# A change to a kernel

A Trainium2 kernel in raw Bass for eight cores. Each change is traced through the code before it is run; then its result is given, and at the end why.

## The inputs

From the reference program:

~~~python
kernel_name = 'mk_flamingo_gated_d2_seqx_r8_ea9c28'
~~~

The reference program's inputs, by name, type and shape, before any split over the cores:

~~~text
x: float32 [4, 256, 256]
ctx_1024: float32 [4, 256, 128]
g_xattn: float32 [2]
g_ffn: float32 [2]
L0_xattn_in_proj_w: float32 [256, 128]
L0_xattn_conv_w: float32 [256, 4]
L0_xattn_conv_b: float32 [256]
L0_xattn_x_proj_w: float32 [40, 256]
L0_xattn_dt_proj_w: float32 [256, 8]
L0_xattn_dt_proj_b: float32 [256]
L0_xattn_A_log: float32 [256, 16]
L0_xattn_D: float32 [256]
L0_ffn_gate_w: float32 [14, 256]
L0_ffn_cls_w: float32 [14, 256]
L0_ffn_extra_scale: float32 [14]
L0_ffn_extra_bias: float32 [14]
L0_ffn_wg: float32 [14, 176, 256]
L0_ffn_wu: float32 [14, 176, 256]
L0_ffn_wd: float32 [14, 256, 176]
L0_ffn_sg: float32 [352, 256]
L0_ffn_su: float32 [352, 256]
L0_ffn_sd: float32 [256, 352]
L1_xattn_in_proj_w: float32 [256, 128]
L1_xattn_conv_w: float32 [256, 1, 4]
L1_xattn_conv_b: float32 [256]
L1_xattn_x_proj_w: float32 [40, 256]
L1_xattn_dt_proj_w: float32 [256, 8]
L1_xattn_dt_proj_b: float32 [256]
L1_xattn_A_log: float32 [256, 16]
L1_xattn_D: float32 [256]
L1_ffn_router_w: float32 [16, 256]
L1_ffn_router_bias: float32 [16]
L1_ffn_Wu: float32 [16, 256, 128]
L1_ffn_Wg: float32 [16, 256, 128]
L1_ffn_Wd: float32 [16, 128, 256]
L1_ffn_Su: float32 [1, 256, 256]
L1_ffn_Sg: float32 [1, 256, 256]
L1_ffn_Sd: float32 [1, 256, 256]
~~~

## The kernel

This version passes the check below. Parts that the changes do not touch are left out, as marked.

~~~python
from contextlib import ExitStack
import concourse.bass as bass
from concourse import mybir
import numpy as np
F32 = mybir.dt.float32
BF16 = mybir.dt.bfloat16
F32R = mybir.dt.float32r
U32 = mybir.dt.uint32
ALU = mybir.AluOpType
ACT = mybir.ActivationFunctionType
AX_X = mybir.AxisListType.X
P = 128
CORES = 8
NB = 4
L = 256
D = 256
DCTX = 128
NH = D // P
OWN = L // NH
NS = 16
DR = 8
TAPS = 4
PAD = TAPS - 1
NQ = NS // 2
UNITS = 2 * NQ
GRP = 32
EXPERTS = (14, 16)
INTER = (176, 128)
SHARED = (352, 256)
PIECE = 256
HIDDEN = tuple(EXPERTS[y] * INTER[y] + SHARED[y] for y in range(2))
NP = tuple(HIDDEN[y] // PIECE for y in range(2))
WIDE = NH * 2 * PIECE
EPS = 1e-5
GU_BANKS = 3
STATES = 5
Z_NORM, X_NORM, NORMS = (0, 4), (2, 6), 7
HALF_NORMS = (Z_NORM[1], Z_NORM[1] + 1)
RW = (2 * EXPERTS[0], EXPERTS[1])
TOKENS = (NH, 1)
FFN = [(0, j, t) for j in range(NP[0] - 2) for t in range(NH)]
FFN += [(0, j, t) for t in range(NH) for j in range(NP[0] - 2, NP[0])]
FFN += [(1, j, 0) for j in range(NP[1])]
FIRST = (0, NP[0] * NH)
def columns(parts):
    out, at = {}, 0
    for name, n in parts:
        out[name] = (at, at + n)
        at += n
    return out, at
CONV, CONVCOLS = columns((("w_in", D), ("conv", NH * (TAPS + 1))))
PK, PKCOLS = columns((("D", NH), ("A_log", NH * NS), ("xp", NH * P), ("w_dt", D)))
CONST, CONSTCOLS = columns((("ident", P), ("iota", NS), ("router0", NH * RW[0]), ("router1", NH * RW[1])))
ROW, ROWCOLS = columns((("gates", 4), ("keep", NH), ("scale0", EXPERTS[0]), ("bias0", EXPERTS[0]),
                        ("bias1", EXPERTS[1])))
LAST_UNIT = NQ - 1
HIDDEN_LAG, TURN_LAG, DOWN_LAG = (0, 1), (2, 3), (3, 4)
HIDDEN_AT = {0: (0,), 1: (), 2: (), 3: (1,), 4: (2,), 5: (3, 4)}
GATE_UNIT = 2
LATE_AT = {0: "dt", 2: "dt_exp", 4: "z_norm"}
TURNED_AT = ({20: (18, 19), 21: (20,), 22: (21,)}, {})
DOWN_AT = ({21: (18, 19), 22: (20, 21)}, {11: (7, 8)})
HIDS = 3
EARLY_PLACES = 6
DOWN_SPLITS = [(1, j) for j in range(NP[1])]
SPLIT_LAG, EARLY_DOWNS, DOWN_SLOTS = 2, 4, (7, 11, 15, 20)
SCAN_STEP = 3
DOWN_PLACES = 6
def splits_before(i):
    return sum(1 for y, j, _ in FFN[:i] if (y, j) in DOWN_SPLITS)
def segments(y, j):
    out, f = [], j * PIECE
    while f < (j + 1) * PIECE:
        if f < SHARED[y]:
            e, end = EXPERTS[y], SHARED[y]
        else:
            e = (f - SHARED[y]) // INTER[y]
            end = SHARED[y] + (e + 1) * INTER[y]
        end = min(end, (j + 1) * PIECE)
        out.append((f - j * PIECE, end - j * PIECE, e))
        f = end
    return out
def order():
    o = []
    o.extend([("brep", 0), ("brep", 1), ("crep", 0), ("decay", 0), ("prep", 1), ("bmul", 0)])
    for g in range(NQ):
        o.append(("ccopy", g))
        if g + 1 < NQ:
            o.extend([("decay", g + 1), ("bmul", g + 1)])
        if g in LATE_AT and LATE_AT[g] != "dt":
            o.append((LATE_AT[g], 1))
        o.append(("scan", g))
        if g == GATE_UNIT:
            o.append(("factors", 0))
        if g + 2 < NQ:
            o.append(("brep", g + 2))
        if LATE_AT.get(g) == "dt":
            o.append(("dt", 1))
        o.append(("cmul", g))
        if g + 1 < NQ:
            o.append(("crep", g + 1))
        if g >= 1:
            o.append(("sum", g - 1))
    o.extend([("late", 0), ("sum", NQ - 1)])
    o.extend([("gate", 0), ("rest", 1), ("turn_y", 0), ("renorm", 0), ("turn_x", 0), ("x_parts", 0)])
    o.append(("skip", 1))
    slots, reps, creps = {}, {}, {}
    for p in range(NQ):
        k = SCAN_STEP + 2 * p
        reps[k] = [("brep", NQ + p)]
        creps[k + 1] = [("crep", NQ + p), ("ccopy", NQ + p)]
        for h in range(NH):
            slots.setdefault(k + h, []).extend([("half_decay", (NQ + p, h)), ("half_scan", (NQ + p, h))])
        slots.setdefault(k + 2, []).append(("cmul", NQ + p))
    for j in range(NP[1]):
        slots.setdefault(TOKENS[0] * j + SPLIT_LAG, []).extend([("hi", (1, j)), ("lo", (1, j))])
    for j in range(EARLY_DOWNS):
        slots.setdefault(DOWN_SLOTS[j], []).extend([("down_hi", (1, j)), ("down_lo", (1, j))])
    def ffn(y):
        n = NP[y] * TOKENS[y]
        def turn(steps):
            for m in steps:
                if 0 <= m < n:
                    o.extend([("turn_hid", FIRST[y] + m), ("hid_out", FIRST[y] + m)])
        def low(steps):
            o.extend([("hid_low", FIRST[y] + m) for m in steps if 0 <= m < n and FFN[FIRST[y] + m][:2] in DOWN_SPLITS])
        for k in range(max(DOWN_AT[y]) + 1):
            i = FIRST[y] + k
# ... lines 129 to 131 left out
            if k < n:
                if y == 0:
                    o.extend(creps.get(k, []))
                o.append(("gate_up", i))
                if y == 0:
                    o.extend(reps.get(k, []))
            elif y == 0:
                o.append(("x_first", 0))
# ... lines 140 to 181 left out
    return o
def wait(eng, sem, value):
    if value > 0:
        eng.wait_ge(sem, value)
def build(nc, x_in, ctx_in, conv_in, pack_in, wide_in, down_in, row_in, const_in, sel_in, out):
    with ExitStack() as stack:
        def sb(name, shape, dt=F32, on=stack):
            return on.enter_context(nc.sbuf_tensor(name, shape, dt))
        def ps(name, cols=512, on=stack):
            return on.enter_context(nc.psum_tensor(name, [P, cols], F32))
        def sem(name):
            return stack.enter_context(nc.semaphore(name))
# ... lines 194 to 211 left out
            sp_w = sb("sp_w", [P, 2, NH * L], on=softplus)
            sp_ln = sb("sp_ln", [P, 2, NH * L], on=softplus)
            sp_q = sb("sp_q", [P, 2, NH * L], on=softplus)
        assert DOWN_PLACES * 2 * D == 3 * 2 * NH * L
        down_hi = sb("down_hi", [P, DOWN_PLACES, 2 * D], F32R)
        du = sb("du", [P, 2, NH, L])
        skip = sb("skip", [P, 2, NH, L])
        state = sb("state", [P, STATES, NH * 2 * L])
        c_now = sb("c_now", [P, 2, 2 * L])
        acc = sb("acc", [P, NH, 2, OWN])
        acc_sum = sb("acc_sum", [P, NH, OWN])
        stat = sb("stat", [P, NORMS, 6])
        mv = sb("mv", [P, NORMS, 2])
        rstd = sb("rstd", [P, NORMS])
        minus_half = sb("minus_half", [P, 1])
        normed = sb("normed", [P, NH, D])
        z_shift = sb("z_shift", [P, 2, NH])
        z_normed = sb("z_normed", [P, NH, D])
        z_silu = sb("z_silu", [P, NH, L])
# ... lines 231 to 272 left out
        ps_b = ps("ps_b")
# ... lines 274 to 311 left out
        sp_part = sem("sp_part")
        delta_begun = sem("delta_begun")
        delta_ready = sem("delta_ready")
        du_ready = sem("du_ready")
        skip_ready = sem("skip_ready")
        brep_psum = sem("brep_psum")
        crep_psum = sem("crep_psum")
        c_copied = sem("c_copied")
        dbu_done = sem("dbu_done")
        decay_ready = sem("decay_ready")
        scan_done = sem("scan_done")
        weighted_by_pool = sem("weighted_by_pool")
        weighted_by_vector = sem("weighted_by_vector")
        scan_half = sem("scan_half")
        summed = sem("summed")
        acc_done = sem("acc_done")
        acc_pair = sem("acc_pair")
        acc_whole = sem("acc_whole")
        stat_done = sem("stat_done")
# ... lines 331 to 370 left out
        def pk(y, name):
            a, b = PK[name]
            return pack[y][:, a:b]
        def conv_col(y, name):
            a, b = CONV[name]
            return conv_w[y][:, a:b]
        def const_of(name):
            a, b = CONST[name]
            return const[:, a:b]
        def row_of(name):
            a, b = ROW[name]
            return row[:, a:b]
        ident, iota, keep = const_of("ident"), const_of("iota"), row_of("keep")
        router_w = [const_of(f"router{y}").rearrange("p (d n) -> p d n", d=NH) for y in range(2)]
        def flat(a):
            return a.rearrange("p a b -> p (a b)")
        def in_bank(y, h):
            return (ps_gu[0], ps_gu[1], ps_gu[2], ps_b)[2 * y + h]
        def proj_bank(y):
            return (ps_x, ps_out[0])[y]
        def logits_bank(y):
            return (ps_x, ps_out[1])[y]
        def dt_bank(y):
            return (ps_t, ps_out[0])[y]
        def gu_bank(i):
            return ps_gu[i % GU_BANKS] if i < FIRST[1] else (*ps_gu, ps_b)[(i - FIRST[1]) % (GU_BANKS + 1)]
        def gu_before(i):
            return i - GU_BANKS if i < FIRST[1] + GU_BANKS else i - GU_BANKS - 1
        def b_bank(g):
            return (ps_b, ps_x)[g % 2] if g < NQ else ps_b
        def c_bank(g):
            return ps_out[1][:, 0:2 * L] if g < NQ else ps_t[:, 2 * OWN:4 * OWN]
        def halves_done(g, h):
            return NQ + NH * (g - NQ) + h
        def turn_bank(t):
            return (ps_x, ps_t)[t]
        def turned(t):
            return turn_bank(t)[:, 0:D].rearrange("p (d n) -> p d n", d=NH)
        def hid_bank(i):
            return ps_x if FFN[i][:2] in DOWN_SPLITS and i % 2 else ps_t
        def hid_before(i):
            return next((m for m in reversed(range(i)) if hid_bank(m) is hid_bank(i)), None)
        def pool_weighted(g):
            return g + 1 if g < LAST_UNIT - 1 else g + 2
        def wait_weighted(eng, g):
            eng.wait_ge(weighted_by_pool, pool_weighted(g))
            if g == LAST_UNIT:
                eng.wait_ge(weighted_by_vector, 1)
        def state_read(g):
            return (summed, g + 1) if g < NQ else (acc_done, g - NQ + 1)
        def halve_conv(eng, ops, y):
            eng.wait_ge(conv_s[y], 16)
            ops.tensor_scalar(flat(conv_half[:, y]), conv_col(y, "conv"), 0.5, None, ALU.mult).then_inc(conv_halved[y], 1)
        def softplus_rest(eng, ops, y):
            eng.wait_ge(sp_round, y + 1)
            ops.tensor_tensor(sp_q[:, y], sp_w[:, y], sp_q[:, y], ALU.subtract).then_inc(sp_rest, 1)
        def less_high(eng, ops, y):
            eng.wait_ge(b_high, y + 1)
            eng.wait_ge(proj_copied, y + 1)
            ops.tensor_tensor(rest[2 * GRP:, y], rest[2 * GRP:, y], bstack[2 * GRP:, y], ALU.subtract).then_inc(b_rest, 1)
        def less_mid(eng, ops, y):
            eng.wait_ge(b_mid, y + 1)
            ops.tensor_tensor(bstack[3 * GRP:, y], rest[3 * GRP:, y], bstack[3 * GRP:, y],
                              ALU.subtract).then_inc(b_split, 1)
        def softplus_parts(y):
            return [slice(h * L, (h + 1) * L) for h in range(NH)] if y == 0 else [slice(0, NH * L)]
        def unit(g):
            return state[:, g % STATES].rearrange("p (h i l) -> p h i l", h=NH, i=2)
        def cmul(eng, ops, g, halves):
            c = c_now[:, g % 2].rearrange("p (i l) -> p i l", i=2).unsqueeze(1)
            eng.wait_ge(c_copied, g + 1)
            if g == LAST_UNIT:
                eng.wait_ge(scan_half, 1)
            else:
                eng.wait_ge(scan_done, g + 1)
            states = unit(g)[:, halves]
            return ops.tensor_tensor(states, states, c.broadcast_to([P, halves.stop - halves.start, 2, L]), ALU.mult)
# ... lines 448 to 450 left out
        def _(sp):
            def load(to, src, signal):
                sp.dma_start(to, src).then_inc(signal, 16)
            def raw(y, j):
                load(wide_raw[:, j, 1 - y], wide_in[y][j], raw_s[y][j])
            def down(y, j):
                load(down_w[:, j], down_in[y][j], down_s[j])
# ... lines 458 to 486 left out
            sp.wait_ge(stored, 16)
        @block.gpsimd
        def _(pool):
            nc.gpsimd.memset(idle[:], 0.0).then_inc(idle_set, 1)
            nc.gpsimd.memset(xdt[:], 1.0)
            nc.gpsimd.memset(ones[:], 1.0)
            nc.gpsimd.memset(minus_half[:], -0.5)
            for y in range(2):
                ins = nc.gpsimd.memset(cw[y][:, :, EXPERTS[y]:EXPERTS[y] + 1], 0.5)
            ins.then_inc(const_set, 1)
            def lo(j):
                pool.wait_ge(wide_hi_done, j + 1)
                nc.gpsimd.tensor_tensor(wide_hl[:, j, 0], wide_raw[:, j, 0], wide_hl[:, j, 1].bitcast(F32),
                                        ALU.subtract).then_inc(wide_lo_done, 1)
            def low_down(y, j):
                n = DOWN_SPLITS.index((y, j))
                pool.wait_ge(down_hi_done, n + 1)
                nc.gpsimd.tensor_tensor(down_lo[:, j], down_w[:, j], down_hi[:, n % DOWN_PLACES].bitcast(F32),
                                        ALU.subtract).then_inc(down_lo_done, 1)
            def weigh_u(y):
                pool.wait_ge(pack_s[y], 16)
                pool.wait_ge(u_ready, NH * (y + 1))
                for h in range(NH):
                    ins = nc.gpsimd.tensor_scalar(skip[:, y, h], u[:, y, h], pk(y, "D")[:, h:h + 1], None, ALU.mult)
                ins.then_inc(skip_ready, 1)
            def inverse_std(n):
                pool.wait_ge(eps_done, n + 1)
                nc.gpsimd.tensor_tensor(rstd[:, n:n + 1], rstd[:, n:n + 1], minus_half[:], ALU.pow).then_inc(rstd_done, 1)
            pool.wait_ge(const_set, 1)
            halve_conv(pool, nc.gpsimd, 1)
            less_high(pool, nc.gpsimd, 0)
            less_mid(pool, nc.gpsimd, 0)
            pool.wait_ge(du_ready, 1)
            pool.wait_ge(b_split, 1)
            weigh_u(0)
            for t in range(NH):
                inverse_std(Z_NORM[0] + t)
            def cmul_own(g):
                own = unit(g)[:, :, :, OWN:L]
                c = c_now[:, g % 2, 0:2 * OWN].rearrange("p (i l) -> p i l", i=2)
                pool.wait_ge(c_copied, g + 1)
                pool.wait_ge(scan_done, halves_done(g + 1, 0))
                ins = nc.gpsimd.tensor_tensor(acc[:] if g == NQ else own, own,
                                              c.unsqueeze(1).broadcast_to([P, NH, 2, OWN]), ALU.mult)
                ins.then_inc(weighted_by_pool, 1)
                wait_weighted(pool, g)
                if g == NQ:
                    pool.sem_inc(acc_done, 1)
                else:
                    pool.wait_ge(acc_done, g - NQ)
                    nc.gpsimd.tensor_tensor(acc[:], acc[:], own, ALU.add).then_inc(acc_done, 1)
            for what, arg in steps:
                if what == "cmul":
                    if arg < NQ:
                        whole = slice(0, NH)
                        parts = {LAST_UNIT - 1: (slice(0, 1), slice(1, NH)), LAST_UNIT: (slice(0, 1),)}.get(arg, (whole,))
                        for part in parts:
                            cmul(pool, nc.gpsimd, arg, part).then_inc(weighted_by_pool, 1)
                    else:
                        cmul_own(arg)
                elif what == "rest":
                    softplus_rest(pool, nc.gpsimd, arg)
                elif what == "skip":
                    weigh_u(arg)
# ... lines 551 to 554 left out
                elif what == "renorm":
                    for t in range(TOKENS[arg]):
                        inverse_std(X_NORM[arg] + t)
                elif what == "z_own":
                    for t in range(NH):
                        inverse_std(Z_NORM[1] + t)
        @block.scalar
        def _(act):
            def copy(to, src):
                return nc.scalar.activation(to, src, ACT.Identity)
            def hi(j):
                act.wait_ge(raw_s[1][j], 16)
                act.wait_ge(gu_psum, NH * (j + 1))
                copy(wide_hl[:, j, 1], wide_raw[:, j, 0]).then_inc(wide_hi_done, 1)
            def high_down(y, j):
                act.wait_ge(down_s[j], 16 * (y + 1))
                n = DOWN_SPLITS.index((y, j))
                if n < DOWN_PLACES:
                    act.wait_ge(du_ready, 2)
                else:
                    before = DOWN_SPLITS[n - DOWN_PLACES]
                    act.wait_ge(down_done, max(i for i, step in enumerate(FFN) if step[:2] == before) + 1)
                copy(down_hi[:, n % DOWN_PLACES], down_w[:, j]).then_inc(down_hi_done, 1)
            def first_tap(y):
                act.wait_ge(conv_halved[y], 1)
                for h in range(NH):
                    act.wait_ge(proj_psum, NH * y + h + 1)
                    nc.scalar.activation(xc[:, y, h], in_bank(y, h)[:, PAD:PAD + L], ACT.Identity,
                                         bias=conv_half[:, y, h, TAPS:TAPS + 1],
                                         scale=conv_half[:, y, h, PAD:PAD + 1]).then_inc(tap_begun, 1)
            def conv_out(y):
                for h in range(NH):
                    act.wait_ge(tap_done[h], PAD * (y + 1))
                    nc.scalar.activation(v_th[:, y, h * L:(h + 1) * L], xc[:, y, h], ACT.Tanh).then_inc(conv_tanh, 1)
            def proj_out(y):
                act.wait_ge(xdbl_psum, y + 1)
                act.wait_ge(const_set, 1)
                copy(xdt[0:DR, y], proj_bank(y)[0:DR, 0:L]).then_inc(xdt_ready, 1)
                copy(bstack[:, y], proj_bank(y)[:, 0:L]).then_inc(b_high, 1)
                copy(rest[2 * GRP:, y], proj_bank(y)[2 * GRP:, 0:L]).then_inc(proj_copied, 1)
            def dt_in(y):
                act.wait_ge(dt_psum, y + 1)
                nc.scalar.activation(sp_w[:, y], dt_bank(y)[:], ACT.Abs).then_inc(dt_abs, 1)
            def dt_exp_of(y):
                act.wait_ge(dt_abs, y + 1)
                nc.scalar.activation(sp_w[:, y], sp_w[:, y], ACT.Exp, scale=-1.0).then_inc(dt_exp, 1)
            def dt_log(y):
                act.wait_ge(dt_exp, y + 1)
                for part in softplus_parts(y):
                    nc.scalar.activation(sp_ln[:, y, part], sp_w[:, y, part], ACT.Ln,
                                         bias=ones[:, 0:1]).then_inc(dt_ln, 1)
# ... lines 606 to 608 left out
            def a_out(y):
                act.wait_ge(pack_s[y], 16)
                nc.scalar.activation(a_neg[:, y], pk(y, "A_log"), ACT.Exp).then_inc(a_exp, 1)
# ... lines 612 to 622 left out
            def half_decays(g, h):
                act.wait_ge(delta_ready, 2)
                act.wait_ge(a_ready, 2)
                act.wait_ge(edge_set, 3)
                act.wait_ge(scan_done, halves_done(g, h))
                for i in range(2):
                    n = h * NS + 2 * (g - NQ) + i
                    ins = nc.scalar.activation(ps_x[:, i * L + 1:(i + 1) * L], delta[:, 1, h, 1:L], ACT.Exp,
                                               scale=a_neg[:, 1, n:n + 1])
                ins.then_inc(decay_ready, 1)
            def decays(g):
                act.wait_ge(delta_ready, 1)
                act.wait_ge(a_ready, 1)
                if g == 0:
                    act.wait_ge(edge_set, 2)
                wait(act, scan_done, g - 1)
                for h in range(NH):
                    for i in range(2):
                        o, n = (h * 2 + i) * L, h * NS + 2 * g + i
                        ins = nc.scalar.activation(ps_decay[g % 2][:, o + 1:o + L], delta[:, 0, h, 1:L], ACT.Exp,
                                                   scale=a_neg[:, 0, n:n + 1])
                ins.then_inc(decay_ready, 1)
            for what, arg in steps:
                if what == "ccopy":
                    cols = 2 * L if arg < NQ else 2 * OWN
                    act.wait_ge(crep_psum, arg + 1)
                    if arg >= 2:
                        wait_weighted(act, arg - 2)
                    copy(c_now[:, arg % 2, 0:cols], c_bank(arg)).then_inc(c_copied, 1)
                elif what == "decay":
                    decays(arg)
                elif what == "half_decay":
                    half_decays(*arg)
                elif what == "hi":
                    hi(arg[1])
                elif what == "down_hi":
                    high_down(*arg)
                elif what == "prep":
                    a_out(1)
                    proj_out(1)
# ... lines 663 to 668 left out
                elif what == "dt":
                    dt_in(1)
                    copy(sp_w[:, 0], dt_bank(1)[:]).then_inc(dt_taken, 1)
                elif what == "dt_exp":
                    dt_exp_of(1)
# ... lines 674 to 694 left out
                elif what == "x_parts":
                    if arg:
                        act.wait_ge(xn_psum, NH + 1)
                        copy(xn_hi[:, :, 0:OWN], turned(0)).then_inc(xn_hi_ready, 1)
                        act.wait_ge(xn_lo_ready, 1)
                    for t in range(TOKENS[arg]):
                        act.wait_ge(xn_psum, NH * arg + t + 1)
                        copy(xn_next[:, :, t * P:(t + 1) * P], turned(t)).then_inc(xn_next_ready, 1)
                elif what == "scores":
                    if arg == 0:
# ... lines 705 to 712 left out
                elif what == "tanh":
                    act.wait_ge(gu_psum, arg + 1)
                    wait(act, hid_done, arg + 1 - HIDS)
                    nc.scalar.activation(th[:, arg % HIDS], gu_bank(arg)[:, 0:PIECE], ACT.Tanh,
                                         scale=0.5).then_inc(tanh_done, 1)
                elif what == "hid_out":
                    act.wait_ge(hid_psum, arg + 1)
                    wait(act, down_done, arg - 1)
                    to = hid_hi if FFN[arg][:2] in DOWN_SPLITS else hid_t
                    copy(flat(to[:, arg % 2]), hid_bank(arg)[:, 0:2 * P]).then_inc(hid_t_ready, 1)
        @block.tensor
        def _(pe):
            def in_proj(y):
                pe.wait_ge(conv_s[y], 16)
                pe.wait_ge(ctx_s[y], 16)
                for h in range(NH):
                    pe.matmul(in_bank(y, h)[:, 0:L + PAD], conv_col(y, "w_in")[:, h * P:(h + 1) * P], ctx_t[:, y],
                              start=True, stop=True).then_inc(proj_psum, 1)
            def proj(y):
                pe.wait_ge(pack_s[y], 16)
                for h in range(NH):
                    pe.wait_ge(u_ready, NH * y + h + 1)
                    mm = pe.matmul(proj_bank(y)[:, 0:L], pk(y, "xp")[:, h * P:(h + 1) * P], u[:, y, h],
                                   start=(h == 0), stop=(h == 1))
                mm.then_inc(xdbl_psum, 1)
            def dt(y):
                pe.wait_ge(xdt_ready, y + 1)
                if y:
                    pe.wait_ge(proj_copied, 2)
                for h in range(NH):
                    mm = pe.matmul(dt_bank(y)[:, h * L:(h + 1) * L], pk(y, "w_dt")[0:DR + 1, h * P:(h + 1) * P],
                                   xdt[0:DR + 1, y], start=True, stop=True)
                mm.then_inc(dt_psum, 1)
            def keep_warm(bank, n):
                for _ in range(n):
                    pe.matmul(bank[:], idle[:, 0:P], idle[:], start=True, stop=True)
# ... lines 749 to 756 left out
            def rep(bank, g, first, part, done):
                n = part.stop - part.start
                for i in range(2):
                    col = first + 2 * (g % NQ) + i
                    mm = pe.matmul(bank[:, i * n:(i + 1) * n], sel[:, col:col + 1].broadcast_to([P, P]),
                                   bstack[:, g // NQ, part], start=True, stop=True)
                mm.then_inc(done, 1)
            def add_up(g):
# ... lines 765 to 769 left out
                if g >= LAST_UNIT - 1:
                    for h in (range(NH) if g < LAST_UNIT else reversed(range(NH))):
                        if g == LAST_UNIT and h:
                            pe.wait_ge(weighted_by_vector, 1)
                        else:
                            pe.wait_ge(weighted_by_pool, pool_weighted(g) - (1 if g < LAST_UNIT and h == 0 else 0))
                        for i in range(2):
                            mm = pe.matmul(ps_out[0][:, h * L:(h + 1) * L], ident, unit(g)[:, h, i], start=False,
                                           stop=(g == LAST_UNIT and h == 0 and i == 1))
                else:
                    wait_weighted(pe, g)
                    for i in range(2):
                        mm = pe.matmul(ps_out[0][:], ident, unit(g)[:, :, i], start=False, stop=False)
                mm.then_inc(summed, 1)
            copies = [0]
            def turn(bank, tiles, done):
                for n, tile in enumerate(tiles):
                    mm = pe.transpose(bank[:, n * P:(n + 1) * P], tile, ident)
                mm.then_inc(done, 1)
            for what, arg in steps:
                if what == "brep":
                    pe.wait_ge(b_split, arg // NQ + 1)
                    if arg == 0:
                        pe.wait_ge(sel_s, 16)
                    wait(pe, dbu_done, arg - 1 if arg < NQ else halves_done(arg, 0))
                    rep(b_bank(arg), arg, 0, slice(0, L), brep_psum)
                elif what == "crep":
                    if arg == 0:
                        pe.wait_ge(b_split, 1)
                    else:
                        pe.wait_ge(c_copied, arg)
                    if arg >= NQ:
                        pe.wait_ge(hid_t_ready, SCAN_STEP + 1 + 2 * (arg - NQ) - TURN_LAG[0])
                    rep(c_bank(arg), arg, NS, slice(0, L) if arg < NQ else slice(OWN, L), crep_psum)
                    copies[0] = arg + 1
                elif what == "sum":
                    add_up(arg)
                elif what == "prep":
                    proj(1)
                elif what == "dt":
                    dt(1)
                elif what == "turn_y":
                    if arg:
                        keep_warm(ps_b, 8)
                        pe.wait_ge(mv_done, Z_NORM[1] + NH)
                        keep_warm(ps_b, 6)
                        pe.wait_ge(rstd_done, Z_NORM[1] + NH)
                        keep_warm(ps_b, 2)
                    for t in range(TOKENS[arg]):
# ... lines 819 to 835 left out
                elif what == "gate_up":
                    y, j, t = FFN[arg]
                    toks = slice(t * P, (t + 1) * P)
                    wait(pe, hid_done, gu_before(arg) + 1)
                    if y == 0:
                        if j == 0:
# ... lines 842 to 856 left out
                elif what == "turn_hid":
# ... lines 858 to 861 left out
                    if before is not None:
                        pe.wait_ge(hid_t_ready, before + 1)
                        wait(pe, hid_lo_ready, splits_before(before + 1))
                    for blk in range(2):
                        mm = pe.transpose(hid_bank(arg)[:, blk * P:(blk + 1) * P], hid[:, arg % HIDS, blk * P:(blk + 1) * P], ident)
# ... lines 867 to 887 left out
        def _(dve):
            def conv(y):
                dve.wait_ge(conv_halved[y], 1)
                for n, k in enumerate(reversed(range(PAD))):
                    for h in range(NH):
                        if n == 0:
                            dve.wait_ge(tap_begun, NH * y + h + 1)
                        else:
                            dve.wait_ge(tap_done[h], PAD * y + n)
                        nc.vector.scalar_tensor_tensor(out=xc[:, y, h], in0=in_bank(y, h)[:, k:k + L],
                                                       scalar=conv_half[:, y, h, k:k + 1], in1=xc[:, y, h],
                                                       op0=ALU.mult, op1=ALU.add).then_inc(tap_done[h], 1)
            def silu_conv(y):
                for h in range(NH):
                    dve.wait_ge(conv_tanh, NH * y + h + 1)
                    nc.vector.scalar_tensor_tensor(out=u[:, y, h], in0=v_th[:, y, h * L:(h + 1) * L], scalar=1.0,
                                                   in1=xc[:, y, h], op0=ALU.add, op1=ALU.mult).then_inc(u_ready, 1)
            def split_b(y, part):
                if part == 0:
                    less_high(dve, nc.vector, y)
                elif part == 1:
                    dve.wait_ge(b_rest, y + 1)
                    nc.vector.tensor_copy(bstack[2 * GRP:, y], rest[2 * GRP:, y]).then_inc(b_mid, 1)
                else:
                    less_mid(dve, nc.vector, y)
            def softplus_start(y):
                w, q = sp_w[:, y], sp_q[:, y]
                dve.wait_ge(dt_exp, y + 1)
                nc.vector.tensor_scalar(q, w, 1.0, -1.0, ALU.add, ALU.add).then_inc(sp_round, 1)
                if y == 0:
                    softplus_rest(dve, nc.vector, y)
            def softplus_part(y):
                dve.wait_ge(sp_rest, y + 1)
                raw = sp_w[:, 0] if y else dt_bank(0)[:]
                if y:
                    dve.wait_ge(dt_taken, 1)
                nc.vector.scalar_tensor_tensor(out=sp_q[:, y], in0=raw, scalar=0.0, in1=sp_q[:, y], op0=ALU.max,
                                               op1=ALU.add).then_inc(sp_part, 1)
            def softplus_end(y):
                dve.wait_ge(sp_part, y + 1)
                for n, part in enumerate(softplus_parts(y)):
                    dve.wait_ge(dt_ln, NH * y + n + 1)
                    ins = nc.vector.tensor_tensor(flat(delta[:, y])[:, part], sp_ln[:, y, part], sp_q[:, y, part], ALU.add)
                    ins.then_inc(delta_begun if y == n == 0 else delta_ready, 1)
            def delta_u(y):
                if y == 0:
                    dve.wait_ge(delta_begun, 1)
                    nc.vector.tensor_tensor(du[:, 0, 0], delta[:, 0, 0], u[:, 0, 0], ALU.mult)
                dve.wait_ge(delta_ready, y + 1)
                if y == 0:
                    nc.vector.tensor_tensor(du[:, 0, 1], delta[:, 0, 1], u[:, 0, 1], ALU.mult).then_inc(du_ready, 1)
                    return
                nc.vector.scalar_tensor_tensor(out=du[:, 1, :, 0:OWN], in0=delta[:, 1, :, 0:OWN], scalar=keep[:, 1:2],
                                               in1=u[:, 1, :, 0:OWN], op0=ALU.mult, op1=ALU.mult)
                nc.vector.tensor_tensor(du[:, 1, :, OWN:L], delta[:, 1, :, OWN:L], u[:, 1, :, OWN:L],
                                        ALU.mult).then_inc(du_ready, 1)
            holds = [0]
            def hold():
                nc.vector.memset(pause[:, holds[0]:holds[0] + 1], 0.0)
                holds[0] += 1
            def stats(n, src):
                hold()
                nc.vector.bn_stats(stat[:, n], src).then_inc(stat_done, 1)
            def moments(n, between=None):
                dve.wait_ge(stat_done, n + 1)
                hold()
                nc.vector.bn_aggr(mv[:, n], stat[:, n]).then_inc(mv_done, 1)
                if between:
                    between()
                dve.wait_ge(mv_done, n + 1)
                nc.vector.tensor_scalar(rstd[:, n:n + 1], mv[:, n, 1:2], EPS, 4.0 if n in HALF_NORMS else 1.0, ALU.add,
                                        ALU.mult).then_inc(eps_done, 1)
            def normalise(n, to, src):
                dve.wait_ge(mv_done, n + 1)
                dve.wait_ge(rstd_done, n + 1)
                return nc.vector.tensor_scalar(to, src, mv[:, n, 0:1], rstd[:, n:n + 1], ALU.subtract, ALU.mult)
# ... lines 964 to 972 left out
            def a_negate(y):
                dve.wait_ge(a_exp, y + 1)
                nc.vector.tensor_scalar(a_neg[:, y], a_neg[:, y], -1.0, None, ALU.mult).then_inc(a_ready, 1)
# ... lines 976 to 985 left out
            def shift(y, t):
                n = Z_NORM[y] + t
                dve.wait_ge(rstd_done, n + 1)
                nc.vector.scalar_tensor_tensor(out=z_shift[:, y, t:t + 1], in0=mv[:, n, 0:1], scalar=-1.0,
                                               in1=rstd[:, n:n + 1], op0=ALU.mult, op1=ALU.mult).then_inc(z_shifted, 1)
            def factors():
                for t in range(NH):
                    shift(0, t)
                dve.wait_ge(gate_tanh, 1)
                nc.vector.tensor_scalar(gate_f[:, 0:1], gate_f[:, 0:1], 0.5, None, ALU.mult).then_inc(gate_ready, 1)
            def late():
                dve.wait_ge(z_normed_s, 1)
                dve.wait_ge(z_tanh, 1)
                nc.vector.scalar_tensor_tensor(out=flat(z_silu[:]), in0=flat(z_silu[:]), scalar=1.0,
                                               in1=flat(z_normed[:]), op0=ALU.add, op1=ALU.mult).then_inc(z_silu_done, 1)
                softplus_start(1)
                dve.wait_ge(row_s, 16)
                dve.wait_ge(const_s, 16)
                dve.wait_ge(gate_ready, 1)
# ... lines 1005 to 1019 left out
            def sum_of_pairs():
                dve.wait_ge(acc_done, NQ)
                nc.vector.tensor_tensor(acc_sum[:], acc[:, :, 0], acc[:, :, 1], ALU.add).then_inc(acc_pair, 1)
                dve.wait_ge(acc_pair, 1)
                dve.wait_ge(skip_ready, 2)
                nc.vector.tensor_tensor(acc_sum[:], acc_sum[:], skip[:, 1, :, OWN:L], ALU.add).then_inc(acc_whole, 1)
            def add_ffn(t):
                dve.wait_ge(down_done, FFN.index((0, NP[0] - 1, t)) + 1)
                nc.vector.scalar_tensor_tensor(out=x[:, t], in0=ps_out[t][:, 0:D], scalar=gate_f[:, 2:3], in1=x[:, t],
                                               op0=ALU.mult, op1=ALU.add).then_inc(x_added, 1)
            def z_own():
                def pick(t):
                    dve.wait_ge(z_begun, t + 1)
                    nc.vector.scalar_tensor_tensor(out=z_pick[:, t], in0=x[:, t, OWN:D], scalar=keep[:, 1:2],
                                                   in1=z_pick[:, t], op0=ALU.mult, op1=ALU.add).then_inc(z_picked, 1)
# ... lines 1035 to 1055 left out
            def running(y, t):
                return x[:, t] if y == 0 else x_own[:]
# ... lines 1058 to 1078 left out
            def chain(ins):
                count[0] += 1
                ins.then_inc(router_step, 1)
                dve.wait_ge(router_step, count[0])
            def over(y, a):
                return a.unsqueeze(2).broadcast_to([P, TOKENS[y], EXPERTS[y]])
            def routed(y):
                return lg[:, 0:TOKENS[y], 0:EXPERTS[y]] if y else r_b[:, :, 0:EXPERTS[y]]
            def logits_out(y):
                nt = TOKENS[y]
                dve.wait_ge(logits_psum, y + 1)
                src = logits_bank(y)[:, 0:nt * 32].rearrange("p (t n) -> p t n", t=nt)[:, :, 0:RW[y]]
                nc.vector.tensor_copy(lg[:, 0:nt, 0:RW[y]], src).then_inc(logits_done, 1)
                if y == 0:
                    dve.wait_ge(logits_done, 1)
                    edges = ps_x[:].rearrange("p (i l) -> p i l", i=2)[:, :, 0:1]
                    nc.vector.memset(edges, 0.0).then_inc(edge_set, 1)
# ... lines 1096 to 1109 left out
            def softmax():
                e, total = r_e[:, 0:NH, 0:EXPERTS[0]], r_sum[:, 0:NH]
                dve.wait_ge(router_exp, 1)
                chain(nc.vector.tensor_reduce(total, e, AX_X, ALU.add))
                chain(nc.vector.reciprocal(total, total))
                count[0] += 1
                nc.vector.tensor_tensor(e, e, over(0, total), ALU.mult).then_inc(router_step, 1)
            def rank(y):
                nt, ne = TOKENS[y], EXPERTS[y]
                def wide(a):
                    return a.unsqueeze(1).broadcast_to([P, nt, ne])
# ... lines 1121 to 1135 left out
                for place, to in ((0, mk), (1, a)):
                    ins = nc.vector.tensor_tensor(to, wide(iota[:, 0:ne]),
                                                  top_f[:, 0:nt, place:place + 1].broadcast_to([P, nt, ne]), ALU.is_equal)
                chain(ins)
                chain(nc.vector.tensor_tensor(mk, mk, a, ALU.add))
# ... lines 1141 to 1152 left out
            def hidden(i):
                y, j, t = FFN[i]
                dve.wait_ge(silu_done, i + 1)
                if j:
                    dve.wait_ge(cw_ready, y + 1)
                wait(dve, hid_psum, i + 1 - HIDS)
                for f0, f1, e in segments(y, j):
                    ins = nc.vector.scalar_tensor_tensor(out=hid[:, i % HIDS, f0:f1],
                                                         in0=gu_bank(i)[:, PIECE + f0:PIECE + f1],
                                                         scalar=cw[y][:, t, e:e + 1], in1=th[:, i % HIDS, f0:f1],
                                                         op0=ALU.mult, op1=ALU.mult)
                ins.then_inc(hid_done, 1)
            for what, arg in steps:
                if what == "bmul":
                    dve.wait_ge(du_ready, 1)
                    dve.wait_ge(brep_psum, arg + 1)
                    if arg >= STATES:
                        dve.wait_ge(*state_read(arg - STATES))
                    b = b_bank(arg)[:].rearrange("p (i l) -> p i l", i=2)
                    nc.vector.tensor_tensor(unit(arg), du[:, 0].unsqueeze(2).broadcast_to([P, NH, 2, L]),
                                            b.unsqueeze(1).broadcast_to([P, NH, 2, L]), ALU.mult).then_inc(dbu_done, 1)
                elif what == "scan":
                    dve.wait_ge(dbu_done, arg + 1)
                    dve.wait_ge(decay_ready, arg + 1)
                    s, a = state[:, arg % STATES], ps_decay[arg % 2]
                    if arg == LAST_UNIT:
                        half = NH * L
                        nc.vector.tensor_tensor_scan(s[:, 0:half], a[:, 0:half], s[:, 0:half], 0.0, ALU.mult,
                                                     ALU.add).then_inc(scan_half, 1)
                        nc.vector.tensor_tensor_scan(s[:, half:], a[:, half:], s[:, half:], 0.0, ALU.mult,
                                                     ALU.add).then_inc(scan_done, 1)
                    else:
                        nc.vector.tensor_tensor_scan(s, a[:], s, 0.0, ALU.mult, ALU.add).then_inc(scan_done, 1)
                elif what == "half_scan":
                    g, h = arg
                    dve.wait_ge(du_ready, 2)
                    dve.wait_ge(brep_psum, g + 1)
                    dve.wait_ge(*state_read(g - STATES))
                    b = b_bank(g)[:].rearrange("p (i l) -> p i l", i=2)
                    nc.vector.tensor_tensor(unit(g)[:, h], du[:, 1, h].unsqueeze(1).broadcast_to([P, 2, L]), b,
                                            ALU.mult).then_inc(dbu_done, 1)
                    dve.wait_ge(dbu_done, halves_done(g, h) + 1)
                    dve.wait_ge(decay_ready, halves_done(g, h) + 1)
                    s = state[:, g % STATES, h * 2 * L:(h + 1) * 2 * L]
                    nc.vector.tensor_tensor_scan(s, ps_x[:], s, 0.0, ALU.mult, ALU.add).then_inc(scan_done, 1)
                elif what == "cmul" and arg == LAST_UNIT:
                    dve.wait_ge(c_copied, arg + 1)
                    dve.wait_ge(scan_done, arg + 1)
                    c = c_bank(arg).rearrange("p (i l) -> p i l", i=2)
                    nc.vector.tensor_tensor(unit(arg)[:, 1], unit(arg)[:, 1], c, ALU.mult).then_inc(weighted_by_vector, 1)
                elif what == "factors":
                    factors()
# ... lines 1205 to 1247 left out
                elif what == "add_ffn":
                    dve.wait_ge(down_done, len(FFN))
                    nc.vector.scalar_tensor_tensor(out=x_own[:], in0=ps_out[0][:, 0:D], scalar=gate_f[:, 3:4],
                                                   in1=x_own[:], op0=ALU.mult, op1=ALU.add).then_inc(x_added, 1)
def kernel(**inp):
# ... lines 1253 to 1258 left out
    def halves(a):
        return a.reshape(NH, P, -1).transpose(1, 0, 2)
    def packed(y):
        g = lambda n: v[f"L{y}_xattn_{n}"]
        proj = g("x_proj_w").T
        w_dt = np.concatenate([g("dt_proj_w").T, g("dt_proj_b")[None, :], zeros((P - DR - 1, D), np.float32)], 0)
        parts = [halves(g("D")[:, None]), halves(g("A_log")),
                 halves(np.concatenate([proj[:, :DR], zeros((D, GRP - DR), np.float32)] + [proj[:, DR:]] * 3, 1)),
                 w_dt]
        return np.concatenate([p.reshape(P, -1) for p in parts], 1)
    def conv_weights(y):
        g = lambda n: v[f"L{y}_xattn_{n}"]
        taps = np.concatenate([g("conv_w").reshape(D, TAPS), g("conv_b")[:, None]], 1)
        return np.concatenate([g("in_proj_w").T, halves(taps).reshape(P, -1)], 1)
    def expert_weights(gate, up, down):
        n = gate.shape[1] // PIECE
        w = np.stack([gate, up], 1).reshape(NH, P, 2, n, PIECE).transpose(3, 1, 0, 2, 4).reshape(n, P, -1)
        d = down.reshape(n, 2, P, D).transpose(0, 2, 1, 3).reshape(n, P, -1)
        return w, d
# ... lines 1278 to 1287 left out
    shared = {
        "conv0": conv_weights(0), "conv1": conv_weights(1), "pack0": packed(0), "pack1": packed(1),
        "wide0": wide0, "wide1": wide1, "down0": down0, "down1": down1,
        "const": np.concatenate([np.eye(P, dtype=np.float32), np.tile(np.arange(NS, dtype=np.float32), (P, 1)),
# ... lines 1292 to 1296 left out
    def of_core(core):
        b, half = divmod(core, NH)
        ctx = v["ctx_1024"][b].T
        whole = np.concatenate([zeros((DCTX, PAD), np.float32), ctx], 1)
        window = np.concatenate([zeros((DCTX, OWN + PAD), np.float32), ctx[:, :OWN]], 1) if half == 0 else whole
        own = {"x": v["x"][b].reshape(NH, P, D).transpose(1, 0, 2), "ctx": np.stack([whole, window], 1),
               "row": np.concatenate([v["g_xattn"], v["g_ffn"], np.array([1 - half, half], np.float32),
                                      f("extra_scale"), f("extra_bias"), f1("router_bias")])[None, :]}
        arrays = {**shared, **{n: np.ascontiguousarray(a) for n, a in own.items()}}
        return {n + "_in": a for n, a in arrays.items()}
    per_core = [of_core(c) for c in range(CORES)]
    nc = _bacc.Bacc("TRN2", target_bir_lowering=False, num_devices=CORES)
    aps = {n: nc.dram_tensor(n, a.shape, _mybir.dt.from_np(a.dtype), kind="ExternalInput").ap()
           for n, a in per_core[0].items()}
    out = nc.dram_tensor("out", (P, D), _mybir.dt.float32, kind="ExternalOutput").ap()
# ... lines 1312 to 1317 left out
~~~

## The check

Each version is built for the chip and then run in the instruction-level simulator with its race detector on. The run must end, and the outputs must be finite and agree with the reference within bounds. A version can fail by a data race, a semaphore race, a deadlock, NaN or inf, wrong values, a read of memory that it has not written, or a refusal by the build. The simulator fills memory that was never written with NaN and refuses most reads of bytes that still belong to an earlier tile.

## Change 1, to the kernel above

~~~diff
--- before.py
+++ after.py
@@ -54,6 +54,7 @@
 ROW, ROWCOLS = columns((("gates", 4), ("keep", NH), ("scale0", EXPERTS[0]), ("bias0", EXPERTS[0]),
                         ("bias1", EXPERTS[1])))
 LAST_UNIT = NQ - 1
+POOL_UNITS = (2, 5)
 HIDDEN_LAG, TURN_LAG, DOWN_LAG = (0, 1), (2, 3), (3, 4)
 HIDDEN_AT = {0: (0,), 1: (), 2: (), 3: (1,), 4: (2,), 5: (3, 4)}
 GATE_UNIT = 2
@@ -82,21 +83,33 @@
     return out
 def order():
     o = []
-    o.extend([("brep", 0), ("brep", 1), ("crep", 0), ("decay", 0), ("prep", 1), ("bmul", 0)])
+    o.extend([("brep", 0), ("brep", 1), ("crep", 0), ("decay", 0), ("bmul", 0), ("brep", 2), ("b_copy", 2),
+              ("decay", 1), ("ccopy", 0), ("prep", 1), ("bmul", 1)])
     for g in range(NQ):
-        o.append(("ccopy", g))
-        if g + 1 < NQ:
-            o.extend([("decay", g + 1), ("bmul", g + 1)])
+        if g:
+            o.append(("ccopy", g))
+        if 0 < g < NQ - 1:
+            o.append(("decay", g + 1))
+        if g + 1 == POOL_UNITS[1]:
+            o.append(("brep", g + 2))
+        elif g + 1 < NQ and g and g + 1 not in POOL_UNITS:
+            o.append(("bmul", g + 1))
         if g in LATE_AT and LATE_AT[g] != "dt":
             o.append((LATE_AT[g], 1))
+        if g == 2:
+            o.extend([("brep", POOL_UNITS[1]), ("b_copy", POOL_UNITS[1])])
         o.append(("scan", g))
         if g == GATE_UNIT:
             o.append(("factors", 0))
-        if g + 2 < NQ:
+        if 0 < g < NQ - 2 and g + 2 not in (POOL_UNITS[1], POOL_UNITS[1] + 1):
             o.append(("brep", g + 2))
+        if g == 0:
+            o.append(("bmul", POOL_UNITS[0]))
         if LATE_AT.get(g) == "dt":
             o.append(("dt", 1))
         o.append(("cmul", g))
+        if g == 2:
+            o.append(("bmul", POOL_UNITS[1]))
         if g + 1 < NQ:
             o.append(("crep", g + 1))
         if g >= 1:
@@ -218,6 +231,7 @@
         skip = sb("skip", [P, 2, NH, L])
         state = sb("state", [P, STATES, NH * 2 * L])
         c_now = sb("c_now", [P, 2, 2 * L])
+        b_now = sb("b_now", [P, 2 * L])
         acc = sb("acc", [P, NH, 2, OWN])
         acc_sum = sb("acc_sum", [P, NH, OWN])
         stat = sb("stat", [P, NORMS, 6])
@@ -318,6 +332,8 @@
         crep_psum = sem("crep_psum")
         c_copied = sem("c_copied")
         dbu_done = sem("dbu_done")
+        b_copied = sem("b_copied")
+        dbu_by_pool = sem("dbu_by_pool")
         decay_ready = sem("decay_ready")
         scan_done = sem("scan_done")
         weighted_by_pool = sem("weighted_by_pool")
@@ -402,6 +418,12 @@
             return ps_out[1][:, 0:2 * L] if g < NQ else ps_t[:, 2 * OWN:4 * OWN]
         def halves_done(g, h):
             return NQ + NH * (g - NQ) + h
+        def pool_units(g):
+            return sum(1 for n in POOL_UNITS if n <= g)
+        def units_by_vector(g):
+            return g + 1 - pool_units(g)
+        def half_units_by_vector(g, h):
+            return halves_done(g, h) - len(POOL_UNITS)
         def turn_bank(t):
             return (ps_x, ps_t)[t]
         def turned(t):
@@ -519,8 +541,6 @@
             pool.wait_ge(du_ready, 1)
             pool.wait_ge(b_split, 1)
             weigh_u(0)
-            for t in range(NH):
-                inverse_std(Z_NORM[0] + t)
             def cmul_own(g):
                 own = unit(g)[:, :, :, OWN:L]
                 c = c_now[:, g % 2, 0:2 * OWN].rearrange("p (i l) -> p i l", i=2)
@@ -535,8 +555,21 @@
                 else:
                     pool.wait_ge(acc_done, g - NQ)
                     nc.gpsimd.tensor_tensor(acc[:], acc[:], own, ALU.add).then_inc(acc_done, 1)
+            def bmul(g):
+                b = b_now[:].rearrange("p (i l) -> p i l", i=2)
+                pool.wait_ge(du_ready, 1)
+                pool.wait_ge(b_copied, pool_units(g))
+                if g >= STATES:
+                    pool.wait_ge(*state_read(g - STATES))
+                nc.gpsimd.tensor_tensor(unit(g), du[:, 0].unsqueeze(2).broadcast_to([P, NH, 2, L]),
+                                        b.unsqueeze(1).broadcast_to([P, NH, 2, L]), ALU.mult).then_inc(dbu_by_pool, 1)
             for what, arg in steps:
-                if what == "cmul":
+                if what == "bmul" and arg in POOL_UNITS:
+                    bmul(arg)
+                    if arg == POOL_UNITS[0]:
+                        for t in range(NH):
+                            inverse_std(Z_NORM[0] + t)
+                elif what == "cmul":
                     if arg < NQ:
                         whole = slice(0, NH)
                         parts = {LAST_UNIT - 1: (slice(0, 1), slice(1, NH)), LAST_UNIT: (slice(0, 1),)}.get(arg, (whole,))
@@ -649,6 +682,11 @@
                     if arg >= 2:
                         wait_weighted(act, arg - 2)
                     copy(c_now[:, arg % 2, 0:cols], c_bank(arg)).then_inc(c_copied, 1)
+                elif what == "b_copy":
+                    act.wait_ge(brep_psum, arg + 1)
+                    if arg > POOL_UNITS[0]:
+                        act.wait_ge(dbu_by_pool, pool_units(arg) - 1)
+                    copy(b_now[:], b_bank(arg)[:]).then_inc(b_copied, 1)
                 elif what == "decay":
                     decays(arg)
                 elif what == "half_decay":
@@ -791,7 +829,12 @@
                     pe.wait_ge(b_split, arg // NQ + 1)
                     if arg == 0:
                         pe.wait_ge(sel_s, 16)
-                    wait(pe, dbu_done, arg - 1 if arg < NQ else halves_done(arg, 0))
+                    if arg >= NQ:
+                        pe.wait_ge(dbu_done, half_units_by_vector(arg, 0))
+                    elif arg - 2 in POOL_UNITS:
+                        pe.wait_ge(b_copied, pool_units(arg - 2))
+                    elif arg >= 2:
+                        pe.wait_ge(dbu_done, units_by_vector(arg - 2))
                     rep(b_bank(arg), arg, 0, slice(0, L), brep_psum)
                 elif what == "crep":
                     if arg == 0:
@@ -1163,7 +1206,7 @@
                                                          op0=ALU.mult, op1=ALU.mult)
                 ins.then_inc(hid_done, 1)
             for what, arg in steps:
-                if what == "bmul":
+                if what == "bmul" and arg not in POOL_UNITS:
                     dve.wait_ge(du_ready, 1)
                     dve.wait_ge(brep_psum, arg + 1)
                     if arg >= STATES:
@@ -1172,7 +1215,10 @@
                     nc.vector.tensor_tensor(unit(arg), du[:, 0].unsqueeze(2).broadcast_to([P, NH, 2, L]),
                                             b.unsqueeze(1).broadcast_to([P, NH, 2, L]), ALU.mult).then_inc(dbu_done, 1)
                 elif what == "scan":
-                    dve.wait_ge(dbu_done, arg + 1)
+                    if arg in POOL_UNITS:
+                        dve.wait_ge(dbu_by_pool, pool_units(arg))
+                    else:
+                        dve.wait_ge(dbu_done, units_by_vector(arg))
                     dve.wait_ge(decay_ready, arg + 1)
                     s, a = state[:, arg % STATES], ps_decay[arg % 2]
                     if arg == LAST_UNIT:
@@ -1191,7 +1237,7 @@
                     b = b_bank(g)[:].rearrange("p (i l) -> p i l", i=2)
                     nc.vector.tensor_tensor(unit(g)[:, h], du[:, 1, h].unsqueeze(1).broadcast_to([P, 2, L]), b,
                                             ALU.mult).then_inc(dbu_done, 1)
-                    dve.wait_ge(dbu_done, halves_done(g, h) + 1)
+                    dve.wait_ge(dbu_done, half_units_by_vector(g, h) + 1)
                     dve.wait_ge(decay_ready, halves_done(g, h) + 1)
                     s = state[:, g % STATES, h * 2 * L:(h + 1) * 2 * L]
                     nc.vector.tensor_tensor_scan(s, ps_x[:], s, 0.0, ALU.mult, ALU.add).then_inc(scan_done, 1)
~~~

### Trace

1. The diff, in order.
 - `POOL_UNITS = (2, 5)`: a new constant.
 - `order()`: a new prologue, plus new places for `brep`, `b_copy` and `bmul` in the g loop.
 - `b_now` [P, 512] F32 in SBUF; semaphores `b_copied` and `dbu_by_pool`.
 - Helpers `pool_units`, `units_by_vector`, `half_units_by_vector`.
 - Pool: `inverse_std(Z_NORM[0]+t)` moves behind the first pool `bmul`; new `bmul(g)`.
 - Act: `b_copy`. PE: new `brep` waits. DVE: skips pool units; `scan` and `half_scan` waits are recounted.

2. Step list, run by hand (NQ=8).
 - Prologue: brep0, brep1, crep0, decay0, bmul0, brep2, b_copy2, decay1, ccopy0, prep1, bmul1.
 - g=0: no ccopy, decay or bmul; LATE_AT[0]="dt" is skipped; scan0; no brep; bmul2 (Pool); dt; cmul0; crep1.
 - g=1: ccopy1, decay2, bmul2 skipped (2 is a pool unit), scan1, brep3 (3 is not in (5,6)), cmul1, crep2, sum0.
 - g=2: ccopy2, decay3, bmul3, dt_exp, brep5, b_copy5, scan2, factors, brep4, cmul2, bmul5 (Pool), crep3, sum1.
 - g=3: ccopy3, decay4, bmul4, scan3, brep5 suppressed, cmul3, crep4, sum2.
 - g=4: ccopy4, decay5; g+1=5 gives brep6 and no bmul; z_norm; scan4; g+2=6 suppressed; cmul4, crep5, sum3.
 - g=5: ccopy5, decay6, bmul6, scan5, brep7, cmul5, crep6, sum4.
 - g=6: ccopy6, decay7, bmul7, scan6, cmul6, crep7, sum5.
 - g=7: ccopy7, scan7, cmul7, sum6.
 The brep order is 0,1,2,3,5,4,6,7, so 5 precedes 4.

3. Does `brep_psum` still identify the unit? It is one count incremented in PE order. After brep 0,1,2,3 it is 4; brep5 makes it 5; brep4 makes it 6.
 - `b_copy` 5 waits `brep_psum, arg + 1` = 6, which is reached after both 5 and 4.
 - DVE `bmul` 4 waits 5, which brep5 alone satisfies.
 Two things follow to test: whether b_copy5 deadlocks, and whether bmul4 reads its bank too early.

4. The PE waits.
 - brep2: arg-2=0, `dbu_done` ≥ units_by_vector(0)=1.
 - brep3: arg-2=1, `dbu_done` ≥ 2.
 - brep5: arg-2=3, `dbu_done` ≥ units_by_vector(3)=4-1=3, so bmul3 is done with ps_x.
 - brep4: arg-2=2 is a pool unit, `b_copied` ≥ 1.
 - brep6: arg-2=4, `dbu_done` ≥ 5-1=4 (bmul 0,1,3,4).
 - brep7: arg-2=5 is a pool unit, `b_copied` ≥ 2.
 Banks: even units in ps_b, odd in ps_x. Each wait covers the previous user of that bank.

5. Does b_copy5 at 6 hang? Act in order around it: ccopy2, decay3, dt_exp, b_copy5. PE between brep5 and brep4 has only non-PE steps (b_copy5, scan2, factors). brep4 needs `b_copied` ≥ 1 (b_copy2, earlier on Act) and b_split 1. It therefore issues right after brep5 with no dependence on b_copy5. Before brep5, PE needs bmul3 on DVE. bmul3 needs brep3 (`brep_psum` 4) and sits after scan1 on DVE. `dt_exp` on Act needs `dt_abs` only. So count 6 arrives and b_copy5 is merely later than necessary.

6. Does bmul4 read ps_b before brep4 writes it? DVE order: bmul3, scan2, factors, bmul4. bmul4 waits `brep_psum` ≥ 5, which brep5 alone gives.
 - The events between are scan2, which waits `dbu_by_pool` ≥ 1 and `decay_ready` ≥ 3, and the two `shift`s, which wait `rstd_done` and then `gate_tanh`. None concerns brep4.
 - bmul4 has arg 4 < STATES, so no `state_read` wait applies.
 - brep4 follows brep5 on PE directly. Its start needs `b_copied` ≥ 1, met long before by scan2's chain (`dbu_by_pool` 1 follows `b_copied` 1).
 In time brep4 would normally be complete well before scan2 ends. The question is whether a semaphore orders brep4's write before bmul4's read. A wait for 5 is met by brep5's increment.

7. Is there a transitive order through other waits? Candidates for DVE having observed brep4: a wait on something Act does after b_copy5, since b_copy5 waited 6.
 - scan2 waits `decay_ready` ≥ 3: decay2 is in g=1, before b_copy5. decay3 is also before it.
 - `factors` waits `gate_tanh`. Its producer is in left-out Act lines, so its place cannot be read. `gate_tanh` needs only a constant row, and in `steps` the first entry naming the gate is ("gate", 0) after the loop; since `factors` already comes earlier on DVE, the tanh must be issued earlier than that entry or in a listed step before it. The steps on Act between b_copy5 and `factors` are none; the next Act step is ccopy3.
 - `rstd_done` ≥ 2 comes from Pool after bmul2: no relation to brep4.
 - `du_ready` 1 is older.
 So no printed line carries brep4 to bmul4.

8. Could PE's in-order completion close it? The Trainium skill page on TensorE says matmuls start and complete in program order, which puts brep4 after brep5. That is the wrong direction: bmul4 needs brep4 done, and its wait guarantees only brep5. brep4 writes ps_b while DVE may read the same bank; the Trainium skill on PSUM says two engines on one bank × quadrant collide and must be semaphore-guarded. The pair is unordered, and it holds on every schedule as a missing edge. The later half, brep6 after bmul4, is ordered by `dbu_done` 4.

9. Remaining counts.
 - scan waits: scan0 1, scan1 2, scan3 3, scan4 4, scan6 5 (7-2), scan7 6; scan2 `dbu_by_pool` 1, scan5 2. DVE bmuls are 0,1,3,4,6,7, matching.
 - half units: half_units_by_vector(8,0)=6, and the wait for 7 after the ninth unit's first half matches the 6 earlier increments.
 - bmul5 on Pool waits `state_read(0)` = (summed, 1): sum0 is in g=1, after cmul0. It comes after cmul2 on Pool; of the cmuls, sum0 needs cmul0 only. No cycle.
 - `b_now` reuse: b_copy5 waits `dbu_by_pool` ≥ 1. It is on Act, and bmul2 on Pool is earlier than cmul0. Closed.

10. Pool legality and order. `bmul` reads du, b_now and writes state, all SBUF, so the GpSimd PSUM ban is not touched. `inverse_std` behind bmul2 still precedes cmul0. bmul2 waits `b_copied` 1; b_copy2 needs brep2, which needs bmul0 only. The removed early position of `inverse_std` delays `rstd_done`, used by `shift` in `factors` after scan2, which already needs bmul2. `b_now` adds 2 KiB per partition; the total cannot be formed from the printed lines.

11. Prologue on Act: decay0, b_copy2, decay1, ccopy0, prep1. `bmul0` on DVE needs brep0; PE order brep0, brep1, crep0, brep2, then proj(1), whose wait on u_ready is produced on DVE in left-out lines. No cycle is visible.

12. Weighing: deadlock paths close, values would probably be right in timing, since scan2 and the factors lie between. The fault met first is bmul4's read of ps_b under `brep_psum` ≥ 5, a count that brep5 supplies out of order. With the race detector on, brep4's PSUM write against that DVE read has no ordering edge. The forecast is a data race on ps_b; the remaining doubt is an unseen wait that might carry the order.

Verdict before the run: it fails with a data race (chance of passing: 10 in 100).

### Result

The version failed with a data race.

~~~text
PsumBankConflict: PSUM bank conflict (core 0): DVE READ(ps_b) and the earlier PE WRITE(ps_b) both use PSUM bank 6, partitions 0-31, and nothing orders them: the earlier instruction is PE instruction #43 and engine DVE is only synchronized with PE instructions through #41.
Prior Instruction I-878 :  PE Matmult out=[dt.float32@ps_b_set+256:[[512, 128], [1, 256]]] in=[dt.bfloat16@bstack_set:[[512, 128], [1, 256]], dt.bfloat16@sel_set+9:[[32, 128], [0, 128]]] start_tensor_calc=True stop_tensor_calc=True tile_size=(128, 128) tile_position=(0, 0)  update:S[brep_psum]++1
Current Instruction I-1652 : DVE TensorTensor wait:S[brep_psum]>=5 out=[dt.float32@state_set+4096:[[5120, 128], [1, 1024]]] in=[dt.float32@du_set:[[1024, 128], [256, 2], [0, 2], [1, 256]], dt.float32@ps_b_set:[[512, 128], [0, 2], [1, 512]]] op=AluOpType.mult  update:S[dbu_done]++1
~~~

## Trying a fix

Steps 3, 6 and 8 found it. I-1652 is `bmul` 4, whose `S[brep_psum]>=5` is met by `brep` 5; I-878, PE #43, is `brep` 4, beyond #41. PE must issue 4 before 5, so that `arg + 1` names the unit for both readers.

~~~diff
--- before.py
+++ after.py
@@ -98,9 +98,9 @@
             o.append((LATE_AT[g], 1))
         if g == 2:
-            o.extend([("brep", POOL_UNITS[1]), ("b_copy", POOL_UNITS[1])])
+            o.extend([("brep", POOL_UNITS[1] - 1), ("brep", POOL_UNITS[1]), ("b_copy", POOL_UNITS[1])])
         o.append(("scan", g))
         if g == GATE_UNIT:
             o.append(("factors", 0))
-        if 0 < g < NQ - 2 and g + 2 not in (POOL_UNITS[1], POOL_UNITS[1] + 1):
+        if 0 < g < NQ - 2 and g + 2 not in (POOL_UNITS[1] - 1, POOL_UNITS[1], POOL_UNITS[1] + 1):
             o.append(("brep", g + 2))
         if g == 0:
~~~

The `brep` order becomes 0 to 7, each once, so count 5 means `brep` 4 and count 6 means `brep` 5. `brep` 4 needs only `b_copied` 1, given by the earlier `b_copy` 2, so no cycle arises, and `brep` 5 still waits for `bmul` 3. Bank reuse and the `dbu_done` counts stay right. No space is added. What remains is a later fault that the first hid, such as a stale `dbu_done` count in a left-out line. Chance of passing: 87 in 100.

The patched version passed the check.

The run confirms that issuing `brep` 4 ahead of `brep` 5 cures the fault; no later fault showed. It does not show the patched version on a chip. Both edited lines belong together: the first issues `brep` 4 early, the second stops a repeat. `brep` 4 also waits for `b_split` 1, which the try left out; `brep` 0 had already passed that wait on PE. No Pool or DVE work of the change is given up. `brep` 5 now queues behind `brep` 4 on PE. The stale `dbu_done` count that the forecast feared in left-out lines was a guess.

## Why change 1 failed

`brep_psum` is one count, raised by each `brep` in PE order, while its printed readers wait for `arg + 1` (`g + 1` in `half_scan`). That is sound only if PE issues the breps in ascending order, unless something else orders a reader after its own `brep`.

Before the change the loop's single `("brep", g + 2)`, after the first two in the prologue, kept that order.

A chip has the same missing wait: the Trainium skill on PSUM says a PE write and a DVE read in one bank and quadrant at the same time collide, and the read mostly gets wrong data. Scan 2 may usually hide it (not run).

The trace in hindsight. The forecast was right. Steps 3 and 6 decided it, and step 8 rightly saw that PE order points the wrong way. The recounts in steps 4 and 9 hold.

One slip: step 11 says the `u_ready` wait "is produced on DVE in left-out lines", but `silu_conv` prints `.then_inc(u_ready, 1)`; only its calls are left out.

Step 7 reasoned about `gate_tanh`, whose producer is not printed; "engine DVE is only synchronized with PE instructions through #41" settles that no hidden wait carried brep 4. Step 9's `sum0` rests partly on left-out `add_up` lines, though the patched version passed with it. The timing in steps 6 and 12 is a guess: neither was timed.

To carry over. When a change reorders steps that share one counting semaphore, list the producer's new issue order and check that no `arg + 1` wait can be met before that unit's own increment, unless something else orders the two. A wait met only after its own unit, as `b_copy` 5's wait for 6 was, is late but safe, if the increment that meets it has no dependence on the waiter or on anything behind it.
